# A change to a kernel

A Trainium2 kernel in raw Bass. Each change is traced through the code before it is run; then its result is given, and at the end why.

## The inputs

The reference program's inputs, by name, type and shape:

~~~text
x: float32 [6250, 128]
src: int32 [100000]
dst: int32 [100000]
edge_weight: float32 [100000]
L0_gnn_W_pre: float32 [128, 128]
L0_gnn_b_pre: float32 [128]
L0_gnn_W_conv: float32 [3, 128, 128]
L0_gnn_b_conv: float32 [3, 128]
L0_gnn_W_upd: float32 [3, 256, 128]
L0_gnn_b_upd: float32 [3, 128]
L1_gnn_W1: float32 [128, 128]
L1_gnn_b1: float32 [128]
L1_gnn_WA: float32 [128, 128]
L1_gnn_WB: float32 [4, 128]
L1_gnn_W2: float32 [128, 256]
L1_gnn_b2: float32 [128]
L2_gnn_W1: float32 [257, 128]
L2_gnn_b1: float32 [128]
L2_gnn_W2: float32 [128, 128]
L2_gnn_b2: float32 [128]
L2_gnn_U1: float32 [256, 128]
L2_gnn_c1: float32 [128]
L2_gnn_U2: float32 [128, 128]
L2_gnn_c2: float32 [128]
L3_gnn_W_msg: float32 [128, 128]
L3_gnn_b_msg: float32 [128]
L3_gnn_W_att: float32 [256, 1]
L3_gnn_b_att: float32 [1]
L3_gnn_W_ih: float32 [384, 128]
L3_gnn_b_ih: float32 [384]
L3_gnn_W_hh: float32 [384, 128]
L3_gnn_b_hh: float32 [384]
L3_gnn_gamma: float32 [128]
L3_gnn_beta: float32 [128]
~~~

## The kernel

This version passes the check below. Parts that the changes do not touch are left out, as marked.

~~~python
import concourse.bass as bass
from concourse import mybir
from contextlib import ExitStack
D = 128
N = 6250
E = 100000
P = 128
BLOCKS = -(-N // P)
NP_ = BLOCKS * P
TILES = -(-E // P)
GROUP = 4
RING = 16
SLOTS = -(-(TILES + BLOCKS - 1) // RING) * RING
SJ = -(-(SLOTS + GROUP) // P)
SPAD = SJ * P
TPAD = SJ * P
QUADS = SLOTS // GROUP
QPL = RING // GROUP
CREDIT = RING + GROUP
LOOPS = SLOTS // RING
CB = 7
CH = CB * P
# ... lines 23 to 28 stand in the diff
W_L3 = D + 4
EPS = 1e-5
FAR = -10000.0
LOW = -3.0e38
MATS_A0 = ["pre", "c0", "c1", "c2", "n0", "n1", "n2", "s0", "s1", "s2"]
MATS_A3 = ["msg", "ir", "iz", "in", "hr", "hz", "hn", "att_d"]
MATS_B = ["W1", "WA", "o_agg", "o_H", "W1s", "W1d", "W2", "U1h", "U1a", "U2"]
COLS = ["pre", "c0", "c1", "c2", "u0", "u1", "u2", "g_b1", "b2", "c1_", "att", "r", "z", "in", "hn", "r2", "z2", "gamma", "beta"]
ROWS = ["pre", "o1", "b1", "o2", "msg"]
STAGES = [("off", "V", 1), ("slot", "V", 1), ("t_idx", "V", 1), ("t_dl0", "A", 1), ("t_dl", "V", 1), ("t_dlL", "A", 1),
          ("ln0", "A", CHUNKS), ("pre_rows", "V", CHUNKS), ("pre_T", "A", CHUNKS)]
# ... lines 40 to 47 stand in the diff
FIRST = {}
_u = 0
for _name, _, _n in STAGES:
    FIRST[_name] = _u
    _u += _n
def evacs(u):
    return EVAC[:u + 1].count(EVAC[u])
PASSES = ["L0a", "L0b", "L0c", "L1", "L2", "L3"]
def gnn(nc, io, out, debug=None):
    fp32, i32, bf16 = mybir.dt.float32, mybir.dt.int32, mybir.dt.bfloat16
    DVE = mybir.EngineType.DVE
    ALU, ACT = mybir.AluOpType, mybir.ActivationFunctionType
    ctx = ExitStack()
    with ctx:
        def sb(name, shape, dt=fp32):
            return ctx.enter_context(nc.sbuf_tensor(name, shape, dt))
        def sem(name):
            return ctx.enter_context(nc.semaphore(name))
        def dram(name, shape, dt=fp32):
            return nc.dram_tensor(name, shape, dt)
# ... lines 68 to 76 left out
        pl = sb("planes", [P, 6, NP_])
        chunk = lambda p, c: pl[:, p, c * CH:(c + 1) * CH]
        block_of = lambda p, b: pl[:, p, b * P:(b + 1) * P]
        ring = sb("ring", [P, RING, W_L1])
        onehot = sb("onehot", [P, 2, GROUP, P])
        scaled = sb("scaled", [P, 4, MIX * P])
        idxT = sb("idxT", [P, SPAD], i32)
        idx_now = sb("idx_now", [P, 2, RING], i32)
        dlT = sb("dlT", [P, SPAD])
        dl0T = sb("dl0T", [P, SPAD])
        dlLT = sb("dlLT", [P, SPAD])
        blk = sb("blk", [1, SPAD], i32)
        cst = sb("cst", [P, 2 * P])
        slot_id = sb("slot_id", [P, SJ])
        matA = sb("matA", [P, len(MATS_A0), D])
# ... lines 92 to 98 stand in the diff
        side = sb("side", [P, 2, 4])
        st = sb("st", [P, BLOCKS, 6])
        stat = sb("stat", [P, 5, BLOCKS])
        small = sb("small", [P, 10, SJ])
        fl = sb("fl", [P, SJ, 2], i32)
        fli = sb("fli", [P, SJ, 2], i32)
        flf = sb("flf", [P, SJ, 2])
        nt = sb("nt", [P, SJ, 2])
        tsi = sb("tsi", [P, SJ], i32)
        bsi = sb("bsi", [P, SJ], i32)
        ident, iota = cst[:, 0:P], cst[:, P:2 * P]
        A = lambda name: matA[:, MATS_A0.index(name), :]
        A3 = lambda name: matA[:, MATS_A3.index(name), :]
        B = lambda name: matB[:, MATS_B.index(name), :]
        col = lambda name: cols[:, COLS.index(name):COLS.index(name) + 1]
        over_blocks = lambda name, k: brow[:, ROWS.index(name), :].rearrange("p (o d) -> p o d", o=1).broadcast_to([P, k, D])
        ps = ctx.enter_context(nc.psum_tensor("ps", [P, 8, 512], fp32))
        flat = ps[:, :, :].rearrange("p b n -> p (b n)")
        unit = lambda u, n=CH: flat[:, (u % 4) * 1024:(u % 4) * 1024 + n]
        ld_first, ld_cst, ld_x, ld_wA, ld_wB, ld_misc = (sem(f"ld_{n}") for n in ("first", "cst", "x", "wA", "wB", "misc"))
        ld_slots = sem("ld_slots")
        st_slots = sem("st_slots")
        ld_blk = sem("ld_blk")
# ... lines 122 to 128 stand in the diff
        out_A, out_V = sem("out_A"), sem("out_V")
        normed = sem("normed")
        sqrt_in, sqrt_out = sem("sqrt_in"), sem("sqrt_out")
        gathered = [sem(f"gathered{q}") for q in range(QPL)]
# ... lines 133 to 135 left out
        acc_done = sem("acc_done")
# ... lines 137 to 150 left out
        pooled = sem("pooled")
        elem = sem("elem")
        gated = sem("gated")
        x_back = sem("x_back")
# ... lines 155 to 160 stand in the diff
        def free_banks(pe, u):
            if u >= 4:
                pe.wait_ge(out_sem[EVAC[u - 4]], evacs(u - 4))
        def await_out(eng, name, c):
            u = FIRST[name] + c
            eng.wait_ge(out_sem[EVAC[u]], evacs(u))
        def await_unit(eng, name, c):
            eng.wait_ge(node_done, FIRST[name] + c + 1)
        XP = {"L0": 5, "L1": 5, "L2": 1, "L3": 1}
        rows_view = lambda p, w=D: pl[:, p, :].rearrange("p (b d) -> p b d", d=w)
# ... lines 171 to 175 left out
        gotf = pl[:, 3, 0:SJ * 4 * P].rearrange("p (j c e) -> p j c e", j=SJ, c=4)
        base = 4 * SJ * P
        tmpw = lambda n, k=1: pl[:, n, base:base + k * SJ * P]
        eq = tmpw(1).rearrange("p (j e) -> p j e", j=SJ)
        rr = pl[:, 2, SJ * P:3 * SJ * P].rearrange("p (j c e) -> p j c e", j=SJ, c=2)
        dl0r = pl[:, 2, 3 * SJ * P:4 * SJ * P].rearrange("p (j e) -> p j e", j=SJ)
        dlLr = pl[:, 2, 4 * SJ * P:5 * SJ * P].rearrange("p (j e) -> p j e", j=SJ)
        dlr = pl[:, 2, 5 * SJ * P:6 * SJ * P].rearrange("p (j e) -> p j e", j=SJ)
        wpart = pl[:, 4, SPAD:SPAD + 2 * SJ * P].bitcast(bf16).rearrange("p (k j e) -> p k j e", k=4, j=SJ)
        rest = pl[:, 4, 3 * SPAD:4 * SPAD].rearrange("p (j e) -> p j e", j=SJ)
# ... lines 186 to 192 stand in the diff
        selT = part(3, 0, 2).rearrange("p (t n) -> p t n", t=2)
        hid = part(3, 2, 2).rearrange("p (t g n) -> p t g n", t=2, g=GROUP)
        hidT, msg = part(3, 4, 1), part(3, 5, 1)
# ... lines 196 to 199 left out
        sig = scaled
        def used(p, s):
            return s + (CREDIT + p * SLOTS + 1)
        def added(p, s):
            return s + (CREDIT + p * (SLOTS + 1) + 2)
# ... lines 205 to 215 left out
        def _(sp):
            sp.dma_start(fl[:, :, :], io["ends"]).then_inc(ld_first, 16)
            sp.dma_start(cst[:, :], io["cst"][:, 0:2 * P]).then_inc(ld_cst, 16)
            sp.dma_start(pl[:, 4, 4 * SPAD:4 * SPAD + 2 * P], io["cst"][:, 2 * P:4 * P]).then_inc(ld_cst, 16)
            sp.dma_start(slot_id[:, :], io["cst"][:, 4 * P:4 * P + SJ]).then_inc(ld_cst, 16)
            sp.dma_start(iota_s, io["cst"][:, 4 * P + SJ:4 * P + SJ + SPAD]).then_inc(ld_cst, 16)
            sp.dma_start(rows_view(5), io["x"].rearrange("(b p) d -> p b d", p=P)).then_inc(ld_x, 16)
            sp.dma_start(matA[:, :, :], io["matsA0"]).then_inc(ld_wA, 16)
            sp.dma_start(cols[:, :], io["cols"]).then_inc(ld_misc, 16)
            sp.dma_start(side[:, :, :], io["side"]).then_inc(ld_misc, 16)
            sp.dma_start(brow[:, :, :], io["brow"].rearrange("(o r) d -> o r d", o=1).broadcast_to([P, len(ROWS), D])).then_inc(ld_misc, 16)
            sp.dma_start(pick[:, :, :], io["pick"]).then_inc(ld_misc, 16)
            sp.dma_start(cw[:, 0, :], io["w1c"]).then_inc(ld_misc, 16)
            sp.dma_start(matB[:, :, :], io["matsB"]).then_inc(ld_wB, 16)
# ... lines 230 to 244 left out
            def table(stage, t, plane, w=D):
                both = pl[:, plane:plane + 2, :].rearrange("p a n -> p (a n)")
                for c in range(CHUNKS):
                    await_out(sp, stage, c)
                    sp.dma_start(dram_rows(t)[:, c * CB:(c + 1) * CB, :],
                                 both[:, c * CB * w:(c + 1) * CB * w].rearrange("p (b d) -> p b d", d=w)).then_inc(tab_written, 16)
# ... lines 251 to 263 left out
            await_out(sp, "t_idx", 0)
# ... lines 265 to 270 left out
            for c in range(CHUNKS):
                sp.wait_ge(elem, c + 1)
                sp.dma_start(dram_rows(x_keep)[:, c * CB:(c + 1) * CB, :], rows_view(2)[:, c * CB:(c + 1) * CB, :]).then_inc(x_moved, 16)
            table("t1", tab1, 3, W_L1)
            stage_all(3)
            sp.wait_ge(x_moved, 16 * CHUNKS)
            for c in range(CHUNKS):
                sp.wait_ge(pooled, 3 * c + 1)
                sp.dma_start(rows_view(1)[:, c * CB:(c + 1) * CB, :], dram_rows(x_keep)[:, c * CB:(c + 1) * CB, :]).then_inc(x_back, 16)
            sp.dma_start(matA[:, 0:len(MATS_A3), :], io["matsA3"]).then_inc(ld_wA, 16)
            table("t2", tab2, 4)
            sp.wait_ge(tab_written, 16 * CHUNKS * 5)
            stage_idx(4, 0, 0)
            with sp.Fori(0, LOOPS // 2) as i:
# ... lines 285 to 294 left out
            for c in range(CHUNKS):
                await_out(sp, "o3", c)
                sp.dma_start(out.rearrange("(b p) d -> p b d", p=P)[:, c * CB:(c + 1) * CB, :], rows_view(1)[:, c * CB:(c + 1) * CB, :]).then_inc(done, 16)
            sp.wait_ge(done, 16 * CHUNKS)
        @block.gpsimd
        def _(pool):
# ... lines 301 to 322 left out
            gather(3, tab1, W_L1)
            for c in range(CHUNKS):
                for n, (a, b, m) in enumerate(((0, 1, 1), (2, 3, 3), (0, 2, None))):
# ... lines 326 to 337 stand in the diff
            chain = [0]
            def link(ins):
                chain[0] += 1
                ins.then_inc(dve_setup, 1)
                dve.wait_ge(dve_setup, chain[0])
# ... lines 343 to 346 left out
            link(dve.scalar_tensor_tensor(nt[:, :, 1], flf[:, :, 1], 1.0, flf[:, :, 0], ALU.add, ALU.subtract))
            link(dve.tensor_tensor_scan(SM(0), nt[:, :, 0], nt[:, :, 1], 0.0, ALU.mult, ALU.add))
            link(dve.tensor_tensor(SM(1), SM(0), nt[:, :, 1], ALU.subtract))
            await_unit(dve, "off", 0)
            dve.tensor_copy(SM(2), unit(FIRST["off"], SJ)).then_inc(out_V, 1)
            dve.wait_ge(out_V, 1)
# ... lines 353 to 356 left out
            await_unit(dve, "slot", 0)
            dve.tensor_copy(small[:, 3:5, :].rearrange("p c j -> p j c"), unit(FIRST["slot"], 2 * SJ).rearrange("p (j c) -> p j c", c=2)).then_inc(out_V, 1)
            dve.wait_ge(out_V, 2)
# ... lines 360 to 384 left out
            link(dve.tensor_tensor(cw[:, 1, :], cw[:, 0, :], cpart[:, 0, :], ALU.subtract))
            link(dve.tensor_copy(cpart[:, 1, :], cw[:, 1, :]))
            link(dve.tensor_tensor(cw[:, 1, :], cw[:, 1, :], cpart[:, 1, :], ALU.subtract))
            link(dve.tensor_copy(cpart[:, 2, :], cw[:, 1, :]))
            await_unit(dve, "t_idx", 0)
            dve.tensor_copy(idxT[:, :], unit(FIRST["t_idx"], SPAD)).then_inc(out_V, 1)
            await_unit(dve, "t_dl", 0)
            dve.tensor_copy(dlT[:, :], unit(FIRST["t_dl"], SPAD)).then_inc(out_V, 1)
# ... lines 393 to 403 stand in the diff
                link(dve.tensor_tensor(stat[:, 1], stat[:, 1], stat[:, 1], ALU.mult))
                link(dve.tensor_scalar(stat[:, 2], stat[:, 2], 1.0 / D, EPS, ALU.mult, ALU.add))
                link(dve.scalar_tensor_tensor(stat[:, 2], stat[:, 1], 0.25, stat[:, 2], ALU.mult, ALU.add))
                dve.tensor_scalar(stat[:, 0], stat[:, 0], 0.5, None, ALU.mult).then_inc(sqrt_in, 1)
                dve.wait_ge(sqrt_out, n + 1)
                link(dve.reciprocal(stat[:, 4], stat[:, 3]))
                for b in range(BLOCKS):
                    last = dve.tensor_scalar(Y[:, b, :], X[:, b, :], stat[:, 0, b:b + 1], stat[:, 4, b:b + 1], ALU.subtract, ALU.mult)
                    if b % CB == CB - 1:
                        last.then_inc(normed, 1)
            def rows_to(stage, plane, bias=None):
                for c in range(CHUNKS):
                    await_unit(dve, stage, c)
                    src = unit(FIRST[stage] + c).rearrange("p (b d) -> p b d", d=D)
                    dst = rows_view(plane)[:, c * CB:(c + 1) * CB, :]
                    if bias is None:
                        dve.tensor_copy(dst, src).then_inc(out_V, 1)
                    else:
                        dve.tensor_tensor(dst, src, over_blocks(bias, CB), ALU.add).then_inc(out_V, 1)
            def wide_rows(stage, plane, w, bias):
                both = pl[:, plane:plane + 2, :].rearrange("p a n -> p (a n)")[:, 0:BLOCKS * w].rearrange("p (b d) -> p b d", d=w)
                if w == W_L1:
                    dve.memset(both[:, :, D + MIX:ONES], 0.0)
                    dve.memset(both[:, :, ONES:w], 1.0)
                for c in range(CHUNKS):
                    await_unit(dve, stage, c)
                    src = unit(FIRST[stage] + c, CH).rearrange("p (b d) -> p b d", d=D)
                    dst = both[:, c * CB:(c + 1) * CB, 0:D]
                    if bias is None:
                        dve.tensor_copy(dst, src)
                    else:
# ... lines 435 to 445 stand in the diff
                                            over_blocks(bias, CB), ALU.add)
                    if sem_ is not None:
                        ins.then_inc(sem_, 1)
# ... lines 449 to 452 left out
            def one_hots(dl, t, first_slot):
                a = iota.rearrange("p (o n) -> p o n", o=1).broadcast_to([P, GROUP, P])
                b = dl[:, bass.ds(first_slot, GROUP)].rearrange("p (g o) -> p g o", o=1).broadcast_to([P, GROUP, P])
                return dve.tensor_tensor(onehot[:, t % 2], a, b, ALU.is_equal)
            def add_group(p, it, s, bank, ready):
                first = blocks_at(DVE, it * RING + s)
                ready()
                for g in range(GROUP):
                    dve.wait_ge(acc_done, added(p, it * RING + (s + g - 1)))
                    at = pl[:, 0, bass.ds(first[g], P)]
                    dve.tensor_tensor(at, at, ps[:, bank, g * P:(g + 1) * P], ALU.add).then_inc(acc_done, 1)
            def sum_pass(p, dl):
# ... lines 465 to 467 left out
                dve.memset(pl[:, 0, :], 0.0).then_inc(acc_done, 1)
                with dve.Fori(0, LOOPS) as i:
                    for q in range(QPL):
# ... lines 471 to 477 stand in the diff
                sum_pass(l, dl0T)
# ... lines 479 to 486 stand in the diff
            wide_rows("t1", 3, W_L1, None)
            dve.wait_ge(x_moved, 16 * CHUNKS)
            dve.memset(pl[:, 2, :], 0.0)
            await_out(dve, "t1", CHUNKS - 1)
# ... lines 491 to 495 left out
            dve.memset(pl[:, 4, :], 0.0).then_inc(acc_done, 1)
            dve.wait_ge(zeroed, 2)
            def scale_last(it, q, g):
# ... lines 499 to 502 left out
                dve.tensor_scalar(scaled[:, g, (MIX - 1) * P:MIX * P], onehot[:, q % 2, g, :], ring[:, s, D + MIX - 1:D + MIX], None,
                                  ALU.mult).then_inc(scaled_by_v, 1)
            def mix_step(it, q, more=True):
                one_hots(dlT, q + 1, it * RING + (q + 1) * GROUP).then_inc(sel_ready, 1)
                first = blocks_at(DVE, it * RING + q * GROUP)
                for g in range(GROUP):
                    s = q * GROUP + g
                    dve.wait_ge(mm_done, used(3, it * RING + s))
                    dve.wait_ge(acc_done, added(3, it * RING + s - 1))
                    at = pl[:, 0:MIX + 1, bass.ds(first[g], P)]
                    dve.tensor_tensor(at, at, flat[:, (s % 4) * 1024:(s % 4) * 1024 + (MIX + 1) * P].rearrange("p (m n) -> p m n", n=P),
                                      ALU.add).then_inc(acc_done, 1)
# ... lines 515 to 517 left out
                scale_last(0, 0, g)
            with dve.Fori(0, LOOPS - 1) as i:
                for q in range(QPL):
                    mix_step(i, q)
# ... lines 522 to 541 stand in the diff
            rows_to("hb", 5, "b1")
            def transposed_one_hots(it, q):
                dve.wait_ge(mm_done, used(4, it * RING + q * GROUP - 2 * GROUP + GROUP - 1))
                dve.wait_ge(rows_in[q % QPL], (it + (q // QPL)) * 32 + 32)
                dve.tensor_scalar(selT[:, q % 2, :], rowbc[:, q % QPL, 0, :], slot_id[:, 0:1], None, ALU.is_equal).then_inc(st_ready, 1)
            transposed_one_hots(0, 0)
            def max_step(it, q):
                at = LOOPS if isinstance(it, str) else it
                T = at * QPL + q
                if stages_of(it, q, 2):
# ... lines 552 to 555 left out
                    dve.tensor_tensor_scan(run[:, (q - 2) % 2, :], rowbc[:, (q - 2) % QPL, 1, :], msg, before, ALU.add, ALU.max).then_inc(run_ready, 1)
                if not isinstance(it, str):
                    transposed_one_hots(at, q + 1)
                if stages_of(it, q, 2):
                    one_hots(dlLT, q, at * RING + (q - 2) * GROUP).then_inc(sel_ready, 1)
                if stages_of(it, q, 3):
                    add_group(4, at, (q - 3) * GROUP, 5 + (q - 3) % 2, lambda: dve.wait_ge(maxed, T + (QPL - 2)))
            for q in range(QPL):
                max_step(0, q)
            with dve.Fori(1, LOOPS) as i:
                for q in range(QPL):
                    max_step(i, q)
# ... lines 568 to 575 stand in the diff
            dve.tensor_tensor(col("z"), col("z"), col("z2"), ALU.add).then_inc(elem, 1)
            wide_rows("t3", 3, W_L3, "msg")
            def weighted(it, q):
                dve.wait_ge(sig_ready, it * QPL + q + 1)
                for g in range(GROUP):
                    last = dve.scalar_tensor_tensor(onehot[:, q % 2, g, :], iota, dlT[:, bass.ds(it * RING + q * GROUP + g, 1)],
                                                    sig[:, q % 4, g * P:(g + 1) * P], ALU.is_equal, ALU.mult)
# ... lines 583 to 589 left out
            for c in range(CHUNKS):
                await_out(dve, "hn", c)
                link(dve.tensor_tensor(chunk(3, c), chunk(3, c), chunk(5, c), ALU.mult))
                await_unit(dve, "in", c)
                dve.tensor_tensor(chunk(5, c), chunk(3, c), unit(FIRST["in"] + c), ALU.add).then_inc(out_V, 1)
            for c in range(CHUNKS):
                dve.wait_ge(pooled, 3 * CHUNKS + c + 1)
                link(dve.tensor_tensor(chunk(3, c), chunk(3, c), chunk(4, c), ALU.mult))
                link(dve.tensor_tensor(chunk(3, c), chunk(3, c), chunk(5, c), ALU.add))
                n = min(CH, N - c * CH) // 2
                for k in range(2):
                    last = dve.bn_stats(bn[:, 2 * c + k, :], chunk(3, c)[:, k * n:(k + 1) * n])
            link(last)
            link(dve.bn_aggr(fin[:, 0:2], bn[:, :, :].rearrange("p a b -> p (a b)")))
            dve.tensor_scalar(fin[:, 2:3], fin[:, 1:2], EPS, None, ALU.add).then_inc(sqrt_in, 1)
            dve.wait_ge(sqrt_out, 5)
            link(dve.reciprocal(fin[:, 4:5], fin[:, 3:4]))
# ... lines 607 to 622 stand in the diff
            act.activation(dl0T[:, :], unit(FIRST["t_dl0"], SPAD), ACT.Copy).then_inc(out_A, 1)
            await_unit(act, "t_dlL", 0)
            act.activation(dlLT[:, :], unit(FIRST["t_dlL"], SPAD), ACT.Copy).then_inc(out_A, 1)
            def root(n):
                act.wait_ge(sqrt_in, n + 1)
                act.activation(stat[:, 3], stat[:, 2], ACT.Sqrt).then_inc(sqrt_out, 1)
            root(0)
            act.wait_ge(st_slots, 16 * 13)
            from_psum("ln0", lambda c: chunk(4, c), ACT.Relu)
            from_psum("pre_T", lambda c: chunk(2, c), ACT.Identity, "pre")
# ... lines 633 to 641 left out
            await_unit(act, "t1", CHUNKS - 1)
            act.activation(pl[:, 1, :], pl[:, 0, :], ACT.Copy).then_inc(zeroed, 1)
            act.wait_ge(tab_written, 16 * CHUNKS * 4)
            act.activation(pl[:, 3, :], pl[:, 0, :], ACT.Copy).then_inc(zeroed, 1)
            with act.Fori(0, LOOPS) as i:
                for q in range(QPL):
                    act.wait_ge(gathered[q], i * (16 * GROUP) + 16 * GROUP * (3 * LOOPS + 1))
                    act.wait_ge(sel_ready, selected(3, i * QPL + q))
                    for g in range(GROUP):
                        s = q * GROUP + g
                        act.wait_ge(mm_done, used(3, i * RING + s - 4))
                        for m in range(MIX - 1 if g in BY_V else MIX):
                            last = act.activation(scaled[:, s % 4, m * P:(m + 1) * P], onehot[:, q % 2, g, :], ACT.Copy,
# ... lines 655 to 668 stand in the diff
            def max_step(it, q):
                at = LOOPS if isinstance(it, str) else it
                T = at * QPL + q
                if not isinstance(it, str):
                    act.wait_ge(mm_done, used(4, at * RING + q * GROUP + GROUP - 1))
                    act.wait_ge(hidT_done, T + (QPL - 1))
                    act.activation(hid[:, q % 2], ps[:, q % 2, :].rearrange("p (g n) -> p g n", g=GROUP), ACT.Relu).then_inc(hid_out, 1)
                if stages_of(it, q, 1):
                    act.wait_ge(hidT_done, T + QPL)
                    act.wait_ge(msg_done, T + (QPL - 1))
                    act.activation(hidT, ps[:, 2, :], ACT.Copy).then_inc(hidT_out, 1)
                    act.wait_ge(msg_done, T + QPL)
                    act.wait_ge(run_ready, T + (QPL - 1))
                    act.activation(msg, ps[:, 3, :], ACT.Identity, bias=col("b2")).then_inc(msg_out, 1)
                if stages_of(it, q, 2):
                    act.wait_ge(runT_done, T + (QPL - 1))
                    act.wait_ge(maxed, T + (QPL - 2))
                    act.activation(runT[:, :, :], ps[:, 4, :].rearrange("p (g n) -> p g n", g=GROUP), ACT.Copy).then_inc(runT_out, 1)
# ... lines 687 to 698 left out
            def attention(it, q):
# ... lines 700 to 702 left out
                for g in range(GROUP):
                    s = q * GROUP + g
                    last = act.activation(sig[:, q % 4, g * P:(g + 1) * P], pl[:, 5, bass.ds(first[g], P)], ACT.Sigmoid,
                                          bias=ring[:, s % RING, D:D + 1])
# ... lines 707 to 711 left out
            act.activation(sig[:, 0, :], pl[:, 5, 0:512], ACT.Copy).then_inc(sig_ready, 1)
# ... lines 713 to 716 left out
            for c in range(CHUNKS):
                await_out(act, "in", c)
                act.activation(chunk(5, c), chunk(5, c), ACT.Tanh, bias=col("in")).then_inc(gated, 1)
# ... lines 720 to 722 left out
            for c in range(CHUNKS):
                act.activation(chunk(4, c), chunk(3, c), ACT.Identity, scale=fin[:, 5:6], bias=fin[:, 7:8]).then_inc(gated, 1)
        @block.tensor
        def _(pe):
# ... lines 727 to 730 left out
            pe.matmul(unit(u, SJ), ones, SM(1), start=False, stop=True).then_inc(node_done, 1)
# ... lines 732 to 737 left out
            last.then_inc(node_done, 1)
            for name, src, after in (("t_idx", srcf, 10), ("t_dl0", dl0r, 18), ("t_dl", dlr, 20), ("t_dlL", dlLr, 20)):
# ... lines 740 to 742 left out
                for j in range(SJ):
                    last = pe.transpose(unit(u, SPAD)[:, j * P:(j + 1) * P], src[:, j, :], ident)
                last.then_inc(node_done, 1)
            def transposed(stage, plane, ready):
                for c in range(CHUNKS):
                    u = FIRST[stage] + c
                    free_banks(pe, u)
                    ready(c)
                    for b in range(CB):
                        last = pe.transpose(unit(u)[:, b * P:(b + 1) * P], block_of(plane, c * CB + b), ident)
# ... lines 753 to 768 stand in the diff
                return last
            def product(stage, terms, ready):
                for c in range(CHUNKS):
                    u = FIRST[stage] + c
                    free_banks(pe, u)
                    ready(c)
                    for a, z in ((0, 512), (512, CH)):
                        for n, (mat, plane) in enumerate(terms):
                            last = pe.matmul(unit(u)[:, a:z], mat, chunk(plane, c)[:, a:z], start=(n == 0), stop=(n == len(terms) - 1))
                    last.then_inc(node_done, 1)
            def settled(*stages):
                for stage in stages:
                    await_out(pe, stage, CHUNKS - 1)
            def sum_edges(p):
                with pe.Fori(0, LOOPS) as i:
                    for q in range(QPL):
                        pe.wait_ge(gathered[q], i * (16 * GROUP) + 16 * GROUP * (p * LOOPS + 1))
                        pe.wait_ge(sel_ready, selected(p, i * QPL + q))
                        pe.wait_ge(acc_done, added(p, i * RING + (q - 2) * GROUP + GROUP - 1))
# ... lines 788 to 792 left out
            rows_of("pre_rows", [(4, A("pre"))], lambda c: await_out(pe, "ln0", c))
            product("pre_T", [(A("pre"), 4)], lambda c: await_out(pe, "ln0", c))
            settled("pre_rows", "pre_T")
            for l in range(LAYERS):
                sum_edges(l)
                product(f"xn{l}", [(A(f"c{l}"), 0)], lambda c: pe.wait_ge(acc_done, added(l, SLOTS - 1)))
                product(f"h{l}", [(A(f"n{l}"), 1), (A(f"s{l}"), 2)], lambda c: await_out(pe, f"xn{l}", c))
                transposed(f"rows{l}", 2, lambda c: await_out(pe, f"h{l}", c))
# ... lines 801 to 804 left out
            product("H", [(B("W1"), 4)], lambda c: await_out(pe, "ln1", c))
            product("G", [(B("WA"), 5)], lambda c: await_out(pe, "H", c))
            for c in range(CHUNKS):
                u = FIRST["t1"] + c
                free_banks(pe, u)
                await_out(pe, "G", c)
                for b in range(CB):
                    pe.transpose(unit(u)[:, b * P:(b + 1) * P], block_of(5, c * CB + b), ident)
                four_more(u, c, 1, side[:, 0, :]).then_inc(node_done, 1)
            settled("t1")
            pe.wait_ge(acc_done, added(3, -1))
            with pe.Fori(0, LOOPS) as i:
                for q in range(QPL):
                    pe.wait_ge(gathered[q], i * (16 * GROUP) + 16 * GROUP * (3 * LOOPS + 1))
                    pe.wait_ge(sel_ready, selected(3, i * QPL + q))
                    for g in range(GROUP):
                        s = q * GROUP + g
                        pe.wait_ge(scaled_ready, i * RING + s + 1)
                        if g in BY_V:
                            pe.wait_ge(scaled_by_v, i * (QPL * len(BY_V)) + q * len(BY_V) + BY_V.index(g) + 1)
# ... lines 825 to 839 stand in the diff
            settled("t2", "hb")
            pe.wait_ge(c_moved, 48)
            pe.wait_ge(ld_blk, 16)
            def max_step(it, q):
                at = LOOPS if isinstance(it, str) else it
                T = at * QPL + q
                if not isinstance(it, str):
                    first = blocks_at(mybir.EngineType.PE, at * RING + q * GROUP)
                    pe.wait_ge(gathered[q], at * (16 * GROUP) + 16 * GROUP * (4 * LOOPS + 1))
# ... lines 849 to 863 left out
                if stages_of(it, q, 3):
                    pe.wait_ge(runT_out, T + (QPL - 2))
                    pe.wait_ge(sel_ready, selected(4, T - 3))
                    pe.wait_ge(acc_done, added(4, at * RING + (q - 5) * GROUP + GROUP - 1))
# ... lines 868 to 870 left out
                if stages_of(it, q, 1):
                    pe.wait_ge(hidT_out, T + QPL)
                    pe.wait_ge(msg_out, T + (QPL - 1))
                    pe.matmul(ps[:, 3, :], B("W2"), hidT, start=True, stop=True).then_inc(msg_done, 1)
# ... lines 875 to 887 left out
            product("u", [(B("U1h"), 2), (B("U1a"), 0)], lambda c: pe.wait_ge(acc_done, added(4, SLOTS - 1)))
            rows_of("o2", [(3, B("U2"))], lambda c: await_out(pe, "u", c))
            pe.wait_ge(ld_wA, 32)
            transposed("ln3", 3, lambda c: pe.wait_ge(normed, 3 * CHUNKS + c + 1))
            rows_of("t3", [(2, A3("msg"))], lambda c: await_out(pe, "ln3", c), (2, side[:, 1, :]))
            product("ad", [(A3("att_d"), 2)], lambda c: None)
            settled("t3", "ad")
            sum_edges(5)
            all_added = lambda c: pe.wait_ge(acc_done, added(5, SLOTS - 1))
            product("r", [(A3("ir"), 0), (A3("hr"), 2)], all_added)
# ... lines 898 to 904 stand in the diff
    io = {}
    io["x"] = np.concatenate([g["x"], np.zeros((NP_ - N, D), g["x"].dtype)])
    pad = TPAD * P - E
    i32 = g["dst"].dtype
    dst = np.concatenate([g["dst"], np.full(pad, NP_ - 1, i32)])
    src = np.concatenate([g["src"], np.zeros(pad, i32)])
    far = np.full(1, -1, i32)
    rows = [src, dst, np.concatenate([far, dst[:-1]]), np.concatenate([dst[1:], far])]
    io["edges"] = np.stack([r.reshape(TPAD, P) for r in rows], axis=1)
    io["ends"] = dst.reshape(SJ, P, P)[:, :, [0, P - 1]].transpose(1, 0, 2)
# ... lines 915 to 917 left out
    io["cst"] = np.concatenate([
        np.eye(P), np.tile(a, (P, 1)), (a[:, None] < a[None, :]), np.ones((P, P)),
        a[:, None] + P * np.arange(SJ)[None, :], np.tile(np.arange(SPAD), (P, 1))], axis=1).astype(f)
# ... lines 921 to 924 left out
    io["matsA3"] = np.stack([g["L3_gnn_W_msg"]] + [m[k * D:(k + 1) * D].T for m in (ih, hh) for k in range(3)]
                            + [np.broadcast_to(att[D:], (D, P))], axis=1)
    w2, w1, u1 = g["L1_gnn_W2"], g["L2_gnn_W1"], g["L2_gnn_U1"]
    io["matsB"] = np.stack([g["L1_gnn_W1"].T, g["L1_gnn_WA"].T, w2[:, :D].T, w2[:, D:].T,
                            w1[:D], w1[D:2 * D], g["L2_gnn_W2"], u1[:D], u1[D:], g["L2_gnn_U2"]], axis=1)
    bi, bh = g["L3_gnn_b_ih"].reshape(3, D), g["L3_gnn_b_hh"].reshape(3, D)
    io["cols"] = np.stack([g["L0_gnn_b_pre"], *g["L0_gnn_b_conv"], *g["L0_gnn_b_upd"], g["L1_gnn_b1"], g["L2_gnn_b2"],
                           g["L2_gnn_c1"], np.broadcast_to(g["L3_gnn_b_att"], (D,)), bi[0], bi[1], bi[2], bh[2], bh[0], bh[1],
# ... lines 933 to 939 stand in the diff
    import numpy as _np
    import concourse.bacc as _bacc
    from concourse import mybir as _mybir
    from concourse.bass_utils import run_bass_kernel_spmd as _run
    nc = _bacc.Bacc("TRN2", target_bir_lowering=False, num_devices=1)
    arrays, io = {}, {}
    for name, a in lay_out(inputs).items():
        arrays[f"in_{name}"] = a
        io[name] = nc.dram_tensor(f"in_{name}", a.shape, _mybir.dt.from_np(a.dtype), kind="ExternalInput").ap()
    out = nc.dram_tensor("out_0", (NP_, D), _mybir.dt.from_np(_np.dtype("float32")), kind="ExternalOutput").ap()
# ... lines 950 to 952 left out
~~~

## The check

Each version is built for the chip and then run in the instruction-level simulator with its race detector on. The run must end, and the outputs must be finite and agree with the reference within bounds. A version can fail by a data race, a semaphore race, a deadlock, NaN or inf, wrong values, a read of memory that it has not written, or a refusal by the build. The simulator fills memory that was never written with NaN and refuses most reads of bytes that still belong to an earlier tile.

## Change 1, to the kernel above

~~~diff
--- before.py
+++ after.py
@@ -23,6 +23,9 @@
 CHUNKS = BLOCKS // CB
 MIX = 4
 BY_V = (0, 2)
+LAG_O = 2
+PARTS = 3
+BANK_BLOCKS = 14
 LAYERS = 3
 ONES = 160
 W_L1 = ONES + MIX
@@ -40,8 +43,11 @@
 for _l in range(LAYERS):
     STAGES += [(f"xn{_l}", "A", CHUNKS), (f"h{_l}", "A", CHUNKS), (f"rows{_l}", "V", CHUNKS)]
 STAGES += [("ln1", "A", CHUNKS), ("H", "A", CHUNKS), ("G", "A", CHUNKS), ("t1", "V", CHUNKS),
-           ("mix", "V", CHUNKS * MIX), ("o1", "V", CHUNKS),
-           ("ln2", "A", CHUNKS), ("t2", "A", CHUNKS), ("hb", "V", CHUNKS), ("u", "A", CHUNKS), ("o2", "V", CHUNKS),
+           ("sumT", "V", 2), ("meanT", "A", CHUNKS)]
+for _c in range(CHUNKS + LAG_O):
+    STAGES += [(f"mix{_c}", "V", MIX)] if _c < CHUNKS else []
+    STAGES += [(f"o1_{_c - LAG_O}", "V", 1)] if _c >= LAG_O else []
+STAGES += [("ln2", "A", CHUNKS), ("t2", "A", CHUNKS), ("hb", "V", CHUNKS), ("u", "A", CHUNKS), ("o2", "V", CHUNKS),
            ("ln3", "A", CHUNKS), ("t3", "V", CHUNKS), ("ad", "A", CHUNKS),
            ("r", "A", CHUNKS), ("z", "A", CHUNKS), ("hn", "A", CHUNKS), ("in", "V", CHUNKS), ("o3", "V", CHUNKS)]
 EVAC = [e for _, e, n in STAGES for _ in range(n)]
@@ -92,7 +98,7 @@
         matB = sb("matB", [P, len(MATS_B), D])
         cols = sb("cols", [P, len(COLS)])
         brow = sb("brow", [P, len(ROWS), D])
-        pick = sb("pick", [MIX, MIX, P])
+        pick = sb("pick", [PARTS * MIX, MIX, P])
         c9 = sb("c9", [9, D], bf16)
         bn = sb("bn", [P, 2 * CHUNKS, 6])
         fin = sb("fin", [P, 8])
@@ -122,7 +128,9 @@
         tab_written = sem("tab_written")
         x_moved = sem("x_moved")
         maxed = sem("maxed")
-        sw_ready = sem("sw_ready")
+        means_ready = sem("means_ready")
+        mixed = sem("mixed")
+        top = sem("top")
         bn_ready = sem("bn_ready")
         dve_setup = sem("dve_setup")
         node_done = sem("node_done")
@@ -155,6 +163,7 @@
         c_moved = sem("c_moved")
         zeroed = sem("zeroed")
         passed = sem("passed")
+        stats_done = sem("stats_done")
         done = sem("done")
         block = ctx.enter_context(nc.Block())
         out_sem = {"A": out_A, "V": out_V}
@@ -186,7 +195,13 @@
         upper, ones = (pl[:, 4, 4 * SPAD + k * P:4 * SPAD + (k + 1) * P] for k in range(2))
         cw = pl[0:1, 4, 5 * SPAD:5 * SPAD + 2 * D].rearrange("p (c d) -> p c d", c=2)
         cpart = pl[0:1, 4, 5 * SPAD + 2 * D:5 * SPAD + 4 * D].bitcast(bf16).rearrange("p (c d) -> p c d", c=4)[:, 0:3, :]
-        counts = scaled[0:MIX, 0:2, :].rearrange("p a n -> p (a n)")[:, 0:CH]
+        mean = scaled[:, 0, 0:BLOCKS * MIX].rearrange("p (b m) -> p b m", m=MIX)
+        mrest = scaled[:, 1, 0:BLOCKS * MIX].rearrange("p (b m) -> p b m", m=MIX)
+        mpart = scaled[:, 2, 0:BLOCKS * PARTS * MIX // 2].bitcast(bf16).rearrange("p (b k m) -> p b k m", k=PARTS, m=MIX)
+        ident_b = scaled[:, 3, 0:P // 2].bitcast(bf16)
+        pick_b = scaled[0:PARTS * MIX, 3, P // 2:P // 2 + MIX * P // 2].bitcast(bf16).rearrange("p (m n) -> p m n", m=MIX)
+        meanT = pl[0:PARTS * MIX, 4, 0:NP_ // 2].bitcast(bf16)
+        W_S = W_L1 - D
         SM = lambda i: small[:, i, :]
         srcf, dstf, dprevf, dnextf = (gotf[:, :, c, :] for c in range(4))
         part = lambda plane, n, k: pl[:, plane, n * 512:(n + k) * 512]
@@ -326,12 +341,12 @@
                     if m is None:
                         pool.wait_ge(pooled, 3 * c + 2)
                     else:
-                        await_out(pool, "mix", MIX * c + m)
+                        await_out(pool, f"mix{c}", m)
                     pool.tensor_tensor(chunk(a, c), chunk(a, c), chunk(b, c), ALU.add).then_inc(pooled, 1)
             gather(4, tab2, D)
             gather(5, tab3, W_L3)
             for c in range(CHUNKS):
-                pool.wait_ge(gated, 6 * CHUNKS + c + 1)
+                pool.wait_ge(gated, c + 1)
                 pool.tensor_tensor(chunk(3, c), chunk(2, c), chunk(5, c), ALU.subtract).then_inc(pooled, 1)
         @block.vector
         def _(dve):
@@ -393,11 +408,13 @@
             for s_, n_ in ((mm_done, CREDIT), (acc_done, CREDIT), (run_ready, QPL), (hid_out, QPL), (hidT_done, QPL), (hidT_out, QPL),
                            (msg_done, QPL), (msg_out, QPL), (runT_done, QPL), (runT_out, QPL), (maxed, QPL)):
                 dve.sem_inc(s_, n_)
-            def layer_norm(n, xp, yp):
+            def statistics(xp, c):
+                for b in range(c * CB, (c + 1) * CB):
+                    last = dve.bn_stats(st[:, b, :], rows_view(xp)[:, b, :])
+                last.then_inc(stats_done, 1)
+            def normalise(n, xp, yp):
                 X, Y = rows_view(xp), rows_view(yp)
-                for b in range(BLOCKS):
-                    last = dve.bn_stats(st[:, b, :], X[:, b, :])
-                link(last)
+                dve.wait_ge(stats_done, CHUNKS * (n + 1))
                 link(dve.tensor_tensor(stat[:, 0], st[:, :, 1], st[:, :, 4], ALU.add))
                 link(dve.tensor_tensor(stat[:, 1], st[:, :, 1], st[:, :, 4], ALU.subtract))
                 link(dve.tensor_tensor(stat[:, 2], st[:, :, 2], st[:, :, 5], ALU.add))
@@ -435,11 +452,17 @@
                         dve.tensor_tensor(dst, src, over_blocks(bias, CB), ALU.add)
                     dve.tensor_copy(both[:, c * CB:(c + 1) * CB, D:D + 4],
                                     unit(FIRST[stage] + c, CH + 4 * CB)[:, CH:].rearrange("p (b d) -> p b d", d=4)).then_inc(out_V, 1)
-            def add_to_x(stage, plane):
+            def add_chunk(stage, k, plane, c, stats=True):
+                u = FIRST[stage] + k
+                await_unit(dve, stage, k)
+                x = rows_view(plane)[:, c * CB:(c + 1) * CB, :]
+                dve.tensor_tensor(x, x, unit(u).rearrange("p (b d) -> p b d", d=D), ALU.add).then_inc(out_V, 1)
+                if stats:
+                    dve.wait_ge(out_V, evacs(u))
+                    statistics(plane, c)
+            def add_to_x(stage, plane, stats=True):
                 for c in range(CHUNKS):
-                    await_unit(dve, stage, c)
-                    x = rows_view(plane)[:, c * CB:(c + 1) * CB, :]
-                    dve.tensor_tensor(x, x, unit(FIRST[stage] + c).rearrange("p (b d) -> p b d", d=D), ALU.add).then_inc(out_V, 1)
+                    add_chunk(stage, c, plane, c, stats)
             def bias_x(src, dst, bias, sem_=None):
                 for c in range(CHUNKS):
                     ins = dve.tensor_tensor(rows_view(dst)[:, c * CB:(c + 1) * CB, :], rows_view(src)[:, c * CB:(c + 1) * CB, :],
@@ -471,7 +494,9 @@
                         one_hots(dl, q + 1, i * RING + (q + 1) * GROUP).then_inc(sel_ready, 1)
                         add_group(p, i, q * GROUP, q % 2, lambda: dve.wait_ge(mm_done, used(p, i * RING + (q * GROUP + GROUP - 1))))
             dve.wait_ge(ld_x, 16)
-            layer_norm(0, 5, 3)
+            for c in range(CHUNKS):
+                statistics(5, c)
+            normalise(0, 5, 3)
             rows_to("pre_rows", 3, "pre")
             dve.wait_ge(ld_blk, 16)
             for l in range(LAYERS):
@@ -479,8 +504,7 @@
                 if l < LAYERS - 1:
                     rows_to(f"rows{l}", 3)
             add_to_x("rows2", 5)
-            dve.wait_ge(out_V, evacs(FIRST["rows2"] + CHUNKS - 1))
-            layer_norm(1, 5, 3)
+            normalise(1, 5, 3)
             bias_x(5, 2, "o1", elem)
             dve.memset(pl[:, 0, :], 0.0).then_inc(elem, 1)
             await_unit(dve, "t1", 0)
@@ -522,20 +546,38 @@
             for q in range(QPL):
                 mix_step(LOOPS - 1, q, more=q < QPL - 1)
             dve.wait_ge(acc_done, added(3, SLOTS - 1))
-            for c in range(CHUNKS):
-                cnt = pl[0:MIX, 4, 0:1]
-                link(dve.tensor_scalar(counts, pl[32:32 + MIX, 4, c * CH:(c + 1) * CH], 1.0, None, ALU.max))
-                link(dve.reciprocal(counts, counts))
-                w = pl[0:MIX, 4, c * CH:(c + 1) * CH]
-                dve.tensor_tensor(w, w, counts, ALU.mult).then_inc(sw_ready, 1)
-                for m in range(MIX):
-                    await_unit(dve, "mix", MIX * c + m)
-                    dve.wait_ge(gated, 2 + MIX * c + m + 1 - 2)
-                    dve.tensor_tensor(chunk(m, c), chunk(m, c), unit(FIRST["mix"] + MIX * c + m), ALU.mult).then_inc(out_V, 1)
-            dve.wait_ge(x_back, 16 * CHUNKS)
-            add_to_x("o1", 1)
-            dve.wait_ge(out_V, evacs(FIRST["o1"] + CHUNKS - 1))
-            layer_norm(2, 1, 3)
+            dve.tensor_copy(ident_b, ident)
+            dve.tensor_copy(pick_b, pick[:, :, :])
+            banks = [(unit(FIRST["sumT"] + k // 2, 1024)[:, 512 * (k % 2):512 * (k % 2) + n * W_S].rearrange("p (b c) -> p b c", c=W_S),
+                      slice(k * BANK_BLOCKS, k * BANK_BLOCKS + n))
+                     for k, n in enumerate(min(BANK_BLOCKS, BLOCKS - k * BANK_BLOCKS) for k in range(4))]
+            await_unit(dve, "sumT", 1)
+            for sums, b in banks:
+                last = dve.tensor_scalar(stat[:, 3, b], sums[:, :, ONES - D], 1.0, None, ALU.max)
+            link(last)
+            link(dve.reciprocal(stat[:, 4], stat[:, 3]))
+            for k, (sums, b) in enumerate(banks):
+                n = b.stop - b.start
+                last = dve.tensor_tensor(mean[:, b, :], sums[:, :, 0:MIX],
+                                         stat[:, 4, b].rearrange("p (b o) -> p b o", o=1).broadcast_to([P, n, MIX]), ALU.mult)
+                if k % 2:
+                    last.then_inc(out_V, 1)
+            dve.wait_ge(out_V, evacs(FIRST["sumT"] + 1))
+            link(dve.tensor_copy(mpart[:, :, 0, :], mean))
+            link(dve.tensor_tensor(mrest, mean, mpart[:, :, 0, :], ALU.subtract))
+            link(dve.tensor_copy(mpart[:, :, 1, :], mrest))
+            link(dve.tensor_tensor(mrest, mrest, mpart[:, :, 1, :], ALU.subtract))
+            dve.tensor_copy(mpart[:, :, 2, :], mrest).then_inc(means_ready, 1)
+            for c in range(CHUNKS + LAG_O):
+                if c < CHUNKS:
+                    for m in range(MIX):
+                        await_unit(dve, f"mix{c}", m)
+                        dve.wait_ge(mixed, MIX * c + m + 1)
+                        dve.tensor_tensor(chunk(m, c), chunk(m, c), unit(FIRST[f"mix{c}"] + m), ALU.mult).then_inc(out_V, 1)
+                if c >= LAG_O:
+                    dve.wait_ge(x_back, 16 * (c - LAG_O + 1))
+                    add_chunk(f"o1_{c - LAG_O}", 0, 1, c - LAG_O)
+            normalise(2, 1, 3)
             dve.memset(pl[:, 0, :], 0.0).then_inc(acc_done, 1)
             dve.wait_ge(normed, 3 * CHUNKS)
             bias_x(1, 1, "o2")
@@ -568,8 +610,7 @@
             for q in range(3):
                 max_step("end", q)
             add_to_x("o2", 1)
-            dve.wait_ge(out_V, evacs(FIRST["o2"] + CHUNKS - 1))
-            layer_norm(3, 1, 3)
+            normalise(3, 1, 3)
             dve.wait_ge(acc_done, added(5, -2))
             dve.memset(pl[:, 0, :], 0.0).then_inc(acc_done, 1)
             dve.tensor_tensor(col("r"), col("r"), col("r2"), ALU.add).then_inc(elem, 1)
@@ -607,16 +648,15 @@
             link(dve.tensor_tensor(fin[:, 5:6], fin[:, 4:5], col("gamma"), ALU.mult))
             link(dve.tensor_tensor(fin[:, 6:7], fin[:, 0:1], fin[:, 5:6], ALU.mult))
             dve.tensor_tensor(fin[:, 7:8], col("beta"), fin[:, 6:7], ALU.subtract).then_inc(bn_ready, 1)
-            add_to_x("o3", 1)
+            add_to_x("o3", 1, stats=False)
         @block.scalar
         def _(act):
             act.wait_ge(ld_misc, 80)
-            def from_psum(stage, dst, func, bias=None, ready=lambda c: None):
+            def from_psum(stage, dst, func, bias=None, rows=P):
                 for c in range(CHUNKS):
-                    ready(c)
                     await_unit(act, stage, c)
                     if bias is None:
-                        act.activation(dst(c), unit(FIRST[stage] + c), func).then_inc(out_A, 1)
+                        act.activation(dst(c), unit(FIRST[stage] + c)[0:rows], func).then_inc(out_A, 1)
                     else:
                         act.activation(dst(c), unit(FIRST[stage] + c), func, bias=col(bias)).then_inc(out_A, 1)
             await_unit(act, "t_dl0", 0)
@@ -655,14 +695,17 @@
                                                   scale=ring[:, s, D + m:D + m + 1])
                         last.then_inc(scaled_ready, 1)
             act.wait_ge(acc_done, added(3, SLOTS - 1))
-            for c in range(CHUNKS):
-                for m in range(MIX):
-                    act.activation(chunk(m, c), chunk(m, c), ACT.Gelu).then_inc(gated, 1)
-            for c in range(CHUNKS):
-                act.activation(chunk(5, c), chunk(5, c), ACT.Gelu).then_inc(gated, 1)
-            for c in range(CHUNKS):
-                act.wait_ge(pooled, 3 * (c + 1))
-                act.activation(chunk(0, c), chunk(0, c), ACT.Gelu).then_inc(gated, 1)
+            for c in range(CHUNKS + 2):
+                if c < CHUNKS:
+                    for m in range(MIX):
+                        act.activation(chunk(m, c), chunk(m, c), ACT.Gelu).then_inc(mixed, 1)
+                    if c == 0:
+                        from_psum("meanT", lambda c: meanT[:, c * CH:(c + 1) * CH], ACT.Copy, rows=PARTS * MIX)
+                if 1 <= c <= CHUNKS:
+                    act.activation(chunk(5, c - 1), chunk(5, c - 1), ACT.Gelu).then_inc(top, 1)
+                if c >= 2:
+                    act.wait_ge(pooled, 3 * (c - 1))
+                    act.activation(chunk(0, c - 2), chunk(0, c - 2), ACT.Gelu).then_inc(top, 1)
             root(2)
             from_psum("ln2", lambda c: chunk(2, c), ACT.Relu)
             from_psum("t2", lambda c: chunk(4, c), ACT.Copy)
@@ -753,16 +796,18 @@
                     last.then_inc(node_done, 1)
             def rows_of(stage, terms, ready, extra=None):
                 for c in range(CHUNKS):
-                    u = FIRST[stage] + c
-                    free_banks(pe, u)
-                    ready(c)
-                    for b in range(CB):
-                        for n, (plane, mat) in enumerate(terms):
-                            last = pe.matmul(unit(u)[:, b * P:(b + 1) * P], block_of(plane, c * CB + b), mat,
-                                             start=(n == 0), stop=(n == len(terms) - 1))
-                    if extra:
-                        last = four_more(u, c, *extra)
-                    last.then_inc(node_done, 1)
+                    rows_chunk(stage, c, c, terms, lambda: ready(c), extra)
+            def rows_chunk(stage, k, c, terms, ready, extra=None):
+                u = FIRST[stage] + k
+                free_banks(pe, u)
+                ready()
+                for b in range(CB):
+                    for n, (plane, mat) in enumerate(terms):
+                        last = pe.matmul(unit(u)[:, b * P:(b + 1) * P], block_of(plane, c * CB + b), mat,
+                                         start=(n == 0), stop=(n == len(terms) - 1))
+                if extra:
+                    last = four_more(u, c, *extra)
+                last.then_inc(node_done, 1)
             def four_more(u, c, plane, mat):
                 for b in range(CB):
                     last = pe.matmul(unit(u, 1024)[:, CH + 4 * b:CH + 4 * b + 4], block_of(plane, c * CB + b), mat, start=True, stop=True)
@@ -825,15 +870,34 @@
                         pe.wait_ge(acc_done, added(3, i * RING + s - 4))
                         pe.matmul(ps[0:W_L1 - D, 2 * (s % 4) + 1, 0:P], ring[:, s, D:W_L1], onehot[:, q % 2, g, :], start=True, stop=True)
                         pe.matmul(ps[:, 2 * (s % 4), :], ring[:, s, 0:D], scaled[:, s % 4, :], start=True, stop=True).then_inc(mm_done, 1)
-            for c in range(CHUNKS):
-                for m in range(MIX):
-                    u = FIRST["mix"] + MIX * c + m
-                    free_banks(pe, u)
-                    pe.wait_ge(sw_ready, c + 1)
-                    for a, z in ((0, 512), (512, CH)):
-                        last = pe.matmul(unit(u)[:, a:z], pick[0:MIX, m, :], pl[0:MIX, 4, c * CH + a:c * CH + z], start=True, stop=True)
-                    last.then_inc(node_done, 1)
-            rows_of("o1", [(0, B("o_agg")), (5, B("o_H"))], lambda c: pe.wait_ge(gated, 5 * CHUNKS + c + 1))
+            pe.wait_ge(acc_done, added(3, SLOTS - 1))
+            for k in range(2):
+                u = FIRST["sumT"] + k
+                free_banks(pe, u)
+                for b in range(2 * BANK_BLOCKS * k, min(2 * BANK_BLOCKS * (k + 1), BLOCKS)):
+                    at = 512 * (b // BANK_BLOCKS % 2) + b % BANK_BLOCKS * W_S
+                    last = pe.transpose(unit(u, 1024)[:, at:at + W_S], pl[0:W_S, 4, b * P:(b + 1) * P], ident[0:W_S, 0:W_S])
+                last.then_inc(node_done, 1)
+            pe.wait_ge(means_ready, 1)
+            for c in range(CHUNKS):
+                u = FIRST["meanT"] + c
+                free_banks(pe, u)
+                for b in range(CB):
+                    last = pe.matmul(unit(u)[0:PARTS * MIX, b * P:(b + 1) * P], mpart[:, c * CB + b, :, :].rearrange("p k m -> p (k m)"),
+                                     ident_b, start=True, stop=True)
+                last.then_inc(node_done, 1)
+            for c in range(CHUNKS + LAG_O):
+                if c < CHUNKS:
+                    await_out(pe, "meanT", c)
+                    for m in range(MIX):
+                        u = FIRST[f"mix{c}"] + m
+                        free_banks(pe, u)
+                        for a, z in ((0, 512), (512, CH)):
+                            last = pe.matmul(unit(u)[:, a:z], pick_b[:, m, :], meanT[:, c * CH + a:c * CH + z], start=True, stop=True)
+                        last.then_inc(node_done, 1)
+                if c >= LAG_O:
+                    k = c - LAG_O
+                    rows_chunk(f"o1_{k}", 0, k, [(0, B("o_agg")), (5, B("o_H"))], lambda: pe.wait_ge(top, min(2 * k + 3, 2 * CHUNKS)))
             transposed("ln2", 3, lambda c: pe.wait_ge(normed, 2 * CHUNKS + c + 1))
             rows_of("t2", [(2, B("W1s"))], lambda c: await_out(pe, "ln2", c))
             rows_of("hb", [(2, B("W1d"))], lambda c: None)
@@ -898,7 +962,7 @@
             product("z", [(A3("iz"), 0), (A3("hz"), 2)], all_added)
             product("hn", [(A3("hn"), 2)], all_added)
             product("in", [(A3("in"), 0)], all_added)
-            transposed("o3", 4, lambda c: pe.wait_ge(gated, 7 * CHUNKS + c + 1))
+            transposed("o3", 4, lambda c: pe.wait_ge(gated, CHUNKS + c + 1))
 def lay_out(inputs):
     import numpy as np
     g = {k: np.asarray(v) for k, v in inputs.items()}
@@ -933,7 +997,7 @@
                            g["L3_gnn_gamma"], g["L3_gnn_beta"]], axis=1)
     io["brow"] = np.stack([g["L0_gnn_b_pre"], g["L1_gnn_b2"], g["L2_gnn_b1"], g["L2_gnn_c2"], g["L3_gnn_b_msg"]])
     io["side"] = np.stack([g["L1_gnn_WB"].T, np.concatenate([att[:D], np.zeros((D, 3), f)], axis=1)], axis=1)
-    io["pick"] = np.tile((np.arange(MIX)[:, None, None] == np.arange(MIX)[None, :, None]).astype(f), (1, 1, P))
+    io["pick"] = np.tile((np.arange(PARTS * MIX)[:, None, None] % MIX == np.arange(MIX)[None, :, None]).astype(f), (1, 1, P))
     io["w1c"] = np.ascontiguousarray(w1[2 * D:])
     return {k: np.ascontiguousarray(v) for k, v in io.items()}
 def kernel(**inputs):
~~~

### Trace

1. The diff, hunk by hunk.
- Constants LAG_O=2, PARTS=3, BANK_BLOCKS=14. STAGES gains sumT (2, V), meanT (7, A), and interleaved mix0..6 and o1_0..6.
- `pick` becomes [12, 4, 128]. Semaphores means_ready, mixed, top and stats_done arrive; sw_ready goes.
- Views of `scaled` (mean, mrest, mpart, ident_b, pick_b) and `meanT` in plane 4; `counts` goes.
- Pool: stage names and a gated base.
- DVE: statistics split from normalise; add_chunk; a new mean computation; o1 interleaved with mix; partial waits on `x_back`.
- ACT: Gelu loop reordered over mixed and top; meanT evacuation.
- PE: rows_chunk, sumT transposes, meanT matmuls, bf16 mix matmuls, lagged o1.
- gated counts; `io["pick"]`.

2. Sizes. BLOCKS=49, CHUNKS=7, CH=896, W_S=164-128=36. One bank takes 14*36=504 of 512 fp32. The four `banks` entries hold 14, 14, 14 and 7 blocks. For PE, b=28 gives `b // BANK_BLOCKS % 2`=0 in unit 1, and b=48 gives 512+6*36=728. DVE entry k=3 is unit 1 at 512, with seven blocks, so the layouts agree. In `scaled`, mean uses 196 of 512 words, mpart 49*12/2=294, ident_b words 0..63 and pick_b words 64..319 of slot 3. No overlap.

3. Are the summed rows written? Plane 4 rows 0..3 hold the weight sums, and the count is row 32, since the old code read `pl[32:32 + MIX, 4, ...]`. `sums[:, :, ONES - D]` is column 32. Plane 4 is memset whole and the mix matmul writes `ps[0:W_L1 - D, ...]`, so all 36 rows are defined. An empty node gets max(0,1)=1 and no infinite reciprocal.

4. Do the new users of `scaled` collide with earlier work? DVE has waited `acc_done, added(3, SLOTS - 1)`. Each addition waited for `mm_done`, and matmuls complete in program order, so PE has finished reading scaled. PE waits for the same acc_done before transposing plane 4. It then waits `means_ready, 1`, incremented by DVE's last instruction, after ident_b, pick_b and mpart. The dependent DVE pairs are separated by `link` or by the out_V wait. pick comes by ld_misc; DVE also consumes brow and cw from that group, but its wait is in omitted lines.

5. Arithmetic: do three bf16 parts rebuild the mean? mpart index k*4+m meets pick row r with r%4==m, so each product sums three parts into fp32 PSUM. The meanT matmul is [128,12] against the bf16 identity, giving [12,128] per block; each copied value is a bf16 number and survives ACT's bf16 write. Operands match in dtype, and the outputs b*128 stay inside banks, with b=4 starting at 512.

6. meanT overwrites plane 4 rows 0..11, which sumT read. ACT writes only after `await_unit(act, "meanT", c)`, whose matmuls follow means_ready, which follows sumT's completion. PE reads chunk c after `await_out(pe, "meanT", c)`. Later t2 overwrites plane 4 after the mix matmuls are consumed. Closed by node_done and out_A.

7. Do evacuation counts keep stage order? DVE increments out_V twice in the mean step, at k=1 and k=3, for two sumT units. It then goes mix0, mix1, mix2, o1_0, mix3, o1_1 and so on to o1_5, o1_6; STAGES is built in that order. PE issues the same order. meanT unit 4 waits for meanT 0, and ACT evacuates that after only four Gelus. No cycle shows there.

8. The top counter. ACT gives top=1 for chunk(5,0) at c=1; at c=2 it gives 2 for chunk(5,1) and 3 for chunk(0,0). At c=7 it gives 12 and 13, the latter chunk(0,5); at c=8, 14. PE waits 3 for k=0, 13 for k=5 and min(15,14)=14 for k=6. Right. mixed is 4c+m+1, matching DVE. Pool's await on mix{c} covers m=1, then m=3. ACT waits pooled 3(k+1) for chunk(0,k).

9. Can the lag deadlock? DVE at c=2 finishes mix2, then waits x_back and o1_0. PE's o1_0 needs top 3, which needs pooled 3, which needs mix0 and ACT's Gelus for c≤2; ACT's Gelus do not wait for DVE's products. SP's x_back DMA 0 needs pooled 1. Everything precedes the wait, so it ends.

10. Statistics counts: 7, 14, 21, 28 against `CHUNKS * (n + 1)`. add_chunk waits out_V evacs(u) before bn_stats reads. gated: the removed increments were 28+7+7=42=6*CHUNKS, so Tanh now starts at 1 and Identity at 8, as the waits say. `normalise(2, 1, 3)` writes plane 3 after o1_6, hence after pooled 21. These close.

11. x_back. SP issues per chunk:
`sp.wait_ge(pooled, 3 * c + 1)` then a `sp.dma_start(rows_view(1)...)` with `.then_inc(x_back, 16)`.
The old DVE waited `x_back, 16 * CHUNKS`, the total. The new one waits `dve.wait_ge(x_back, 16 * (c - LAG_O + 1))`: 16, 32, ..., 112. Is DMA k known complete when the count reaches 16(k+1)? It is, if only DMA k can be in flight then.

12. Run it. DVE completes mix0, mix1 and mix2 before its first x_back wait. Pool reaches pooled 1, 4 and 7 from those alone; SP may therefore issue DMAs 0, 1 and 2 with no wait on x_back between them. At `x_back >= 16`, up to 48 increments are possible. The Trainium skill's DMA page says a DMA's semaphore counts up to 16 independently finishing engines, and that two DMAs in flight on one semaphore let the wait pass before the earlier one has landed. Eight increments from DMA 0 and eight from DMA 1 meet it.

13. Does another chain order it? PE's o1_0 hangs on top and pooled, not on DMA completion. SP's next issue waits only for pooled. Pool's third addition per chunk waits for pooled. Nothing makes DMA 0 land before DMA 1 starts counting. The same holds in the middle: after mix4, before o1_2, DMAs 2, 3 and 4 may be out against a wait of 48. Only the last wait, 112, is the full total. The consequence is that add_chunk reads plane 1 rows still being loaded.

14. Ranking. Mean computation, bank reuse and counts close. The open place is the shared x_back semaphore with intermediate thresholds: different DMAs' increments can satisfy the wait, on every schedule where pooled runs ahead. Values might still come out right by timing, so a race report on the semaphore is the likely first failure, with a data race on plane 1 behind it.

Verdict before the run: it fails with a semaphore race (chance of passing: 23 in 100).

### Result

The version failed with a semaphore race.

~~~text
SemaphoreRace: SP (I-287) increments semaphore 152:x_back from 16 to 32 and is not ordered after DVE (I-3088)'s wait for it >= 16, which can be met by SP (I-285) (incremented it to 16) and also by this update: on hardware the wait may pass after either.
~~~

## Trying a fix

Steps 11 to 13 found it: SP's I-285 and I-287 are likely DMAs 0 and 1, and DVE's I-3088 the wait for 16 on `x_back`. SP has to await each full count before issuing again; this keeps DVE's partial waits and needs no new semaphore.

~~~diff
--- before.py
+++ after.py
@@ -293,4 +293,5 @@
                 sp.wait_ge(pooled, 3 * c + 1)
                 sp.dma_start(rows_view(1)[:, c * CB:(c + 1) * CB, :], dram_rows(x_keep)[:, c * CB:(c + 1) * CB, :]).then_inc(x_back, 16)
+                sp.wait_ge(x_back, 16 * (c + 1))
             sp.dma_start(matA[:, 0:len(MATS_A3), :], io["matsA3"]).then_inc(ld_wA, 16)
             table("t2", tab2, 4)
~~~

DMA c+1 is now issued only after `x_back` holds all 16 * (c + 1) increments, so its update is ordered after those that DVE's wait counted, and the threshold means the chunk has landed. SP waits only on its own DMA, so no cycle arises, and later SP work keeps its order. The remaining risk is a second fault in the mean computation or the reordered Gelus, hidden until now; the printed counts close there. Chance of passing: 85 in 100.

The patched version passed the check.

The run confirms that waiting for each reload's full count clears the race; the patched version was not run on a chip. The patch cures the fault and gives up overlap between reloads. "SP has to await" is too strong: one semaphore per chunk would do as well. The wait after the seventh reload is more order than needed, since no later increment of `x_back` follows it in the printed lines.

## Why change 1 failed

The deciding rule is in the Trainium skill's DMA page: a semaphore counts a DMA's engines, which finish independently, so two DMAs in flight can fill a partial count together. Before the change the total of 112 protected these lines, since it needs every increment of all seven reloads. On a chip `add_chunk` could add to plane 1 rows not yet loaded (not run here).

The trace in hindsight. The trace's forecast was right, and by the real cause. Steps 11 and 12 decided it, and a recount confirms their numbers: 3 × 16 = 48 and 7 × 16 = 112. One sentence is too broad: step 9 says that ACT's Gelus do not wait for DVE's products, but the Gelu on `chunk(0, c - 2)` waits for `pooled`, as step 8 states, and so follows DVE's mix products. The conclusion of step 9 stands, since at c=2 that wait needs only mix0. The message bears out step 13: the second reload's increment is not ordered after DVE's wait, and nothing printed orders it after the first reload's increments either. The data race on plane 1 in step 14 would be a consequence of the same fault; the message does not report it, and the patched version passed without one. Step 4 left DVE's wait for the load of `pick` to omitted lines; the patched version has the same code there and passed.

To carry over. When a wait counts only some of the DMAs that share a semaphore, check that each DMA it does not count increments the semaphore only after that wait, or only after the increments that the wait counts; otherwise give the DMAs semaphores of their own.
